# A change to a kernel

A Trainium2 kernel in raw Bass. Each change is traced through the code before it is run; then its result is given, and at the end why.

## The inputs

The reference program's inputs, by name, type and shape:

~~~text
L0_attn_x: float32 [4, 512, 256]
L0_attn_Wq: float32 [256, 256]
L0_attn_Wk: float32 [256, 256]
L0_attn_Wv: float32 [256, 256]
L0_attn_Wo: float32 [256, 256]
L0_ffn_gate_w: float32 [16, 256]
L0_ffn_expert_gate_up: float32 [16, 352, 256]
L0_ffn_expert_down: float32 [16, 256, 176]
L0_ffn_shared_gate_up: float32 [1408, 256]
L0_ffn_shared_down: float32 [256, 704]
L0_ffn_shared_gate_vec: float32 [1, 256]
~~~

## The kernel

This version passes the check below. Parts that the changes do not touch are left out, as marked.

~~~python
import math
from contextlib import ExitStack
import concourse.bass as bass
from concourse import mybir
P = 128
B, S, D = 4, 512, 256
H, DH = 16, 16
TB = S // P
NT = B * TB
KT = D // P
E, K, I, SI = 16, 4, 176, 704
EPS = 1e-5
SLOTS = 6
SR = SLOTS * DH
MR = 3
QR = SR + MR
OCT = 8
QUAD = 4
GC = E + 1
GU = 2 * KT * P
SH = -(-SI // P)
FHALF = SI % P
LCOLS = KT * 2 * I + D
SCOLS = LCOLS + D
WCOLS = SCOLS + LCOLS
PAGES = (B * S * K - E) // P + E
TWO_ONES = 1.0 + 0x3F80 / 2 ** 23
ORDER_S = [0, B - 1, 1, 2]
XROW = D + E + 1
XIN, YOUT, ACCS = 12, 6, 3
PACE = 2
PACE_FROM = 2
TAILS = 3
WARM = 18
SPLIT = 4
ROUTED = ("eprob", "prob", "count", "more", "same", "crest", "comb", "mask16", "top", "big")
SLOTTED = ("key", "cmp", "rank")
COUNTED = ("cst", "cst16", "before", "pages", "fresh", "place", "ends", "delta", "idx")
COUNTED_AT = 26432
PARTS = (slice(0, NT - TB), slice(NT - TB, NT))
ZPAGES, ZACC, ZEROS = 10, 5, 17
NEG = -1e30
FINAL = (PARTS[0].stop * P * K - E) // P + E - 1
EARLY, RING, KEPT, HELD = 9, 5, 4, 6
FIRST_AT = (69, 70, 72, 73, 75, 78)
SECOND_AT = (71, 72, 73, 74, 77, 79)
LOOK_AT = (73, 74, 75, 76)
GROUPS = (slice(0, 4), slice(4, 8), slice(8, 12), slice(12, 14), slice(14, 16))
ALU = mybir.AluOpType
ACT = mybir.ActivationFunctionType
AX = mybir.AxisListType
# ... lines 52 to 54 left out
SLOTS_OF = {0: (0, 0, 0, 1, 2, 1), 1: (1, 2, 0, 0, 0, 1)}
MAXU = [(0, 0, 8, 4), (1, 0, 4, 2), (1, 4, 4, 2)] + [(i, h, 2, 1) for i in (2, 3) for h in range(0, OCT, 2)]
SCU = [(0, 0, 2), (0, 2, 2), (1, 0, 2), (1, 2, 2), (2, 0, 4), (3, 0, 4)]
SC_LAST = [1, 3, 4, 5]
A_USERS = {"max": "D", "mturn": "A", "score": "A", "norm": "D", "turn1": "AD"}
P_USERS = {"turn": "AD", "blk": "D", "pair": "D", "v": "A"}
M_USERS = {"wo": "A", "turn2": "AD", "logit": "A", "lturn": "D"}
P_KINDS = {"xn", "turn", "blk", "v", "rot", "high", "split", "mid", "hput", "mput"}
M_KINDS = {"wo", "stat", "mscale", "add", "xn2", "turn2", "logit", "lturn"}
def second_half(item):
    return item[0] in ("score", "pv", "copy", "norm") and item[1] >= QUAD // 2 or item == ("turn1", 1)
def users_of(item):
    return A_USERS.get(item[0]) or M_USERS.get(item[0]) or P_USERS.get(item[0], "")
def apart(eng):
    eng.nop(nofuse=True)
ORDER = [
# ... lines 71 to 87 left out
P_ORDER = [
# ... lines 89 to 93 left out
AP_ORDER = [
# ... lines 95 to 109 left out
AM_ORDER = [
# ... lines 111 to 123 left out
T_ORDER = [
# ... lines 125 to 130 left out
class Segment:
    def __init__(self, items, start, past):
# ... lines 133 to 147 left out
        self.total = n
    def at(self, kind, item):
        return self.start[kind] + self.upto[item][kind]
    def used(self, who, item):
        return self.at(self.index[item][0] + who, item)
    def after(self):
        return {k: self.start[k] + self.total[k] for k in self.total}
FREE = {"a": 0, "aA": 1, "aD": 1, "p": 0, "pA": 0, "pD": 0}
A_RING, P_RING = 3, 1
def segments():
    start, out = FREE, []
    past = None
    for items in [P_ORDER, AP_ORDER] + [ORDER] * (B - 2) + [AM_ORDER, T_ORDER]:
        seg = past = Segment(items, start, past)
        start = seg.after()
        out.append(seg)
    return out
def attention_block(nc, t, x_in, wqkv_in, wpair_in, wo_in, gw_in, rope_in, ids_in, wsh_in, cst_in, cst16_in):
    with ExitStack() as ctx:
        def sb(name, shape, dt=F32):
            return ctx.enter_context(nc.sbuf_tensor(name, shape, dt))
        def sem(name):
            return ctx.enter_context(nc.semaphore(name))
        a_ps = ctx.enter_context(nc.psum_tensor("a_ps", [P, A_RING, 2, 512], F32))
        a16 = a_ps[:].rearrange("p r b n -> p r (b n)").bitcast(BF16)
        p_ps = ctx.enter_context(nc.psum_tensor("p_ps", [P, P_RING, 512], F32))
        att_ps = ctx.enter_context(nc.psum_tensor("att_ps", [P, 512], F32))
# ... lines 175 to 184 left out
        QT = sb("QT", [P, 2, H, S], BF16)
        KTt = sb("KTt", [P, 2, H, S], BF16)
        V = sb("V", [P, TB, H, 2 * DH])
# ... lines 188 to 237 left out
        def own(p, c):
            return c % 2 if p else c
        def xn_at(p, s):
            return xns[s % 2 if p else s]
# ... lines 242 to 292 left out
        def ring_of(seg, item):
            return seg.index[item][0]
        def place(seg, item):
            r = unit(seg, item)
            return p_ps[:, r, :] if ring_of(seg, item) == "p" else a_ps[:, r, 0, :]
        def wait_act(eng, seg, item):
            eng.wait_ge(act_used[ring_of(seg, item)], seg.used("A", item))
        def wait_dve(eng, seg, item):
            eng.wait_ge(dve_used[ring_of(seg, item)], seg.used("D", item))
        def unit(seg, item):
            ring, n = seg.index[item]
            return (seg.start[ring] + n) % (A_RING if ring == "a" else P_RING)
        def wait_unit(eng, seg, item):
            ring = seg.index[item][0]
            eng.wait_ge(ready[ring], seg.at(ring, item))
        def lay(eng, c, p, part):
            if p == 0:
                to = KTt if c % 2 else QT
                for s in range(SLOTS):
                    if SLOTS_OF[c % 2][s] == part:
                        eng.dma_start(to[s:SR:SLOTS, 0, c // 2 * OCT:(c // 2 + 1) * OCT], parted[c][:, part]
                                      ).then_inc(put_in[c // 2], 16)
                return
            to = KTt if c >= 2 else QT
            for s in range(SLOTS):
                if SLOTS_OF[c // 2][s] == part:
                    eng.dma_start(to[s + SLOTS * (c % 2):SR:2 * SLOTS, p % 2], parts[:, c % 2, part]).then_inc(put_in[c % 2], 16)
        def run(eng, emit):
            for n, seg in enumerate(segments()):
                p = n if n < B else None
                m = n - 2 if n > 1 else None
                for item in seg.items:
                    if item[0] == "late":
                        emit(seg.past, item[1:], None, 0, None)
                        continue
                    a = n - 2 if second_half(item) else n - 1 if n > 0 else None
                    emit(seg, item, a, p, m)
        def heads(ap):
            return ap.rearrange("p (h d) -> p h d", d=DH)
        @block.sync
        def _(sp):
# ... lines 334 to 347 left out
            def zero(j):
                rows = slice(j * ZPAGES * P, min(PAGES, (j + 1) * ZPAGES) * P)
                half = t["acc"][1 + j // 4]
                tiles = slice(j % 4 * ZACC * P, min(NT + 1, (j % 4 + 1) * ZACC) * P)
                for to, n in ((t["xs"][rows, :], XROW), (half[tiles, :], D)):
                    count = to.shape[0] // P
                    sp.dma_start(to.rearrange("(n p) d -> p n d", p=P),
                                 zeros[:, 0:n].unsqueeze(1).to_broadcast([P, count, n])).then_inc(t["xs_zeroed"], 16)
            def emit(seg, item, a, p, m):
                kind = item[0]
                if kind == "mturn":
                    g = item[1]
                    sp.wait_ge(a_act, seg.at("aA", item))
                    for part in range(MR):
                        sp.dma_start(QT[SR + part:SR + part + 1, a % 2, g * OCT:(g + 1) * OCT, :],
# ... lines 363 to 367 left out
                elif kind == "hput":
                    c = item[1]
                    sp.wait_ge(high_ready, p * 4 + c + 1)
                    if p >= 2:
                        sp.wait_ge(a_ready, seg.at("a", ("score", QUAD - 1, len(SCU) - 1)))
                    lay(sp, c, p, 0)
                elif kind == "mput":
# ... lines 375 to 379 left out
                elif kind == "consts":
                    sp.wait_ge(v_moved, B)
                    for j in range(1, SH):
                        sp.dma_start(t["raw_w"][:, j - 1], wsh_in[j]).then_inc(t["raw_in"][j], 16)
                    sp.wait_ge(a_dve, seg.past.at("aD", ("lturn",)))
                    sp.dma_start(t["cst"][:], cst_in).then_inc(t["cst_in"], 16)
                    sp.dma_start(t["cst16"][:], cst16_in).then_inc(t["cst_in"], 16)
# ... lines 387 to 389 left out
        def _(pool):
            def scales(n):
                c = slice(n * TB, (n + 1) * TB)
                pool.wait_ge(var_ready, n + 1)
                pool.tensor_scalar(rs[:, c], mv[:, c, 1], EPS, None, ALU.add).then_inc(scale_step, 1)
                pool.tensor_scalar(neg[:, c], mv[:, c, 0], -1.0, None, ALU.mult).then_inc(scale_step, 1)
                pool.wait_ge(scale_step, 2 * n + 1)
                pool.tensor_tensor(rs[:, c], rs[:, c], power[:, 0:TB], ALU.pow).then_inc(root_step, 1)
                pool.wait_ge(root_step, n + 1)
                pool.wait_ge(scale_step, 2 * n + 2)
                pool.tensor_tensor(shift[:, c], neg[:, c], rs[:, c], ALU.mult).then_inc(root_ready, 1)
# ... lines 401 to 420 left out
            def numbers():
                pool.wait_ge(ids_in_sem, 16)
                pool.wait_ge(zeros_set, 1)
                pool.tensor_copy(zeros[:, XROW - 1:XROW].bitcast(mybir.dt.int32), ids[:, NT:NT + 1]).then_inc(zeros_set, 1)
                pool.tensor_copy(xrow[:, :, XROW - 1].bitcast(mybir.dt.int32), ids[:, 0:NT]).then_inc(zeros_set, 1)
            def emit(seg, item, a, p, m):
                kind = item[0]
# ... lines 428 to 454 left out
                elif kind == "score":
                    q, u = item[1:]
                    j, h0, nh = SCU[u]
                    pool.wait_ge(a_act, seg.at("aA", item))
                    w = S - j * P
                    pr = probs[:, (q * len(SCU) + u) % 4, 0:nh * w].rearrange("p (h n) -> p h n", h=nh)[:, :, 0:P]
# ... lines 461 to 466 left out
        def _(act):
# ... lines 468 to 471 left out
            def emit(seg, item, a, p, m):
# ... lines 473 to 542 left out
                elif kind == "score":
# ... lines 544 to 548 left out
                    if old >= 0:
                        act.wait_ge(pv_done, old // len(SCU) * TB + SCU[old % len(SCU)][0] + 1)
                    src = a_ps[:, unit(seg, item)]
                    dst = probs[:, (q * len(SCU) + u) % 4, 0:nh * w]
# ... lines 553 to 582 left out
        def _(dve):
            x_all = t["x"]
            dve.nop(nofuse=True).then_inc(a_dve, 1)
            def statistics(n):
                tiles = range(n * TB, (n + 1) * TB)
                dve.wait_ge(x_in_sem[n], 32 if n == 1 else 16)
                for i in tiles:
                    ins = nc.vector.bn_stats(stats[:, i, :], x_all[:, i, :])
                ins.then_inc(stat_step, 1)
                dve.wait_ge(stat_step, n + 1)
                for i in tiles:
                    ins = nc.vector.bn_aggr(mv[:, i, :], stats[:, i, :])
                ins.then_inc(var_ready, 1)
            def weights_low(lo, staging, hi):
                nc.vector.tensor_tensor(lo, staging, hi.bitcast(F32), ALU.subtract).then_inc(w_lo, 1)
            statistics(0)
            def moments(rows, before):
                for s in range(TB):
                    ins = nc.vector.bn_stats(mstats[:, s, :], rows[:, s, :])
                ins.then_inc(mstep, 1)
                dve.wait_ge(mstep, before + 1)
                for s in range(TB):
                    ins = nc.vector.bn_aggr(mmv[:, s, :], mstats[:, s, :])
                ins.then_inc(mvar_ready, 1)
            def emit(seg, item, a, p, m):
# ... lines 608 to 670 left out
                elif kind == "msplit":
                    g = item[1]
                    o = slice(g * OCT, (g + 1) * OCT)
                    base = (a * 2 + g) * 3
                    dve.wait_ge(a_dve, seg.at("aD", ("max", g, len(MAXU) - 1)))
                    nc.vector.tensor_copy(nparts[:, :, g, 0, :], nmax[:, :, o]).then_inc(nparts_step, 1)
                    dve.wait_ge(nparts_step, base + 1)
# ... lines 678 to 696 left out
                elif kind == "turn1":
                    dve.wait_ge(a_act, seg.at("aA", item))
                    k = item[1]
                    nc.vector.tensor_tensor(attT_lo[:, k, :], a_ps[:, unit(seg, item), 0, :],
                                            attT_hi[:, k, :].bitcast(F32), ALU.subtract).then_inc(a_dve, 1)
                elif kind == "stat":
                    dve.wait_ge(a_act, seg.at("aA", ("wo",)))
                    moments(mix, m * 3)
                elif kind == "add":
# ... lines 706 to 710 left out
                elif kind == "turn2":
                    dve.wait_ge(a_act, seg.at("aA", item))
                    nc.vector.tensor_tensor(x2T_lo[:], a_ps[:, unit(seg, item)], x2T_hi[:].bitcast(F32),
                                            ALU.subtract).then_inc(a_dve, 1)
# ... lines 715 to 718 left out
                elif kind == "route":
                    dve.wait_ge(a_dve, seg.past.at("aD", ("lturn",)))
                    next(routing)
                elif kind == "combine":
# ... lines 723 to 730 left out
        def _(pe):
# ... lines 732 to 735 left out
            def take(seg, item):
                ring, n = seg.index[item]
                size = A_RING if ring == "a" else P_RING
                used = {"A": a_act if ring == "a" else p_act, "D": a_dve if ring == "a" else p_dve}
                first, n = (seg, n - size) if n >= size else (seg.past, n - size)
                if first and first.order[ring]:
                    old = first.order[ring][n]
                    for who in users_of(old):
                        pe.wait_ge(used[who], first.at(ring + who, old))
                return unit(seg, item)
            def emit(seg, item, a, p, m):
# ... lines 747 to 839 left out
                elif kind == "pv":
                    q, j = item[1:]
                    pe.wait_ge(masked, (a * QUAD + q) * len(SCU) + SC_LAST[j] + 1)
                    if j == 0:
                        if q == 0:
# ... lines 845 to 863 left out
                elif kind == "turn1":
                    k = item[1]
                    pe.wait_ge(a_dve, seg.at("aD", ("norm", 2 * k + 1)))
                    r = take(seg, item)
                    for s in range(TB):
# ... lines 869 to 871 left out
                elif kind == "wo":
                    pe.wait_ge(a_dve, seg.at("aD", ("turn1", 1)))
                    r = take(seg, item)
                    for s in range(TB):
# ... lines 876 to 889 left out
                elif kind == "logit":
                    pe.wait_ge(a_dve, seg.at("aD", ("turn2",)))
                    r = take(seg, item)
                    for k in range(KT):
# ... lines 894 to 900 left out
                elif kind == "lturn":
                    pe.wait_ge(a_act, seg.at("aA", ("logit",)))
                    r = take(seg, item)
                    for s in range(TB):
# ... lines 905 to 908 left out
def products(nc, out, left, right, first, last):
    for i, (l, r) in enumerate(((0, 0), (0, 1), (1, 0))):
        ins = nc.tensor.matmul(out, left[l], right[r], start=first and i == 0, stop=last and i == 2)
    return ins
def exponentials(nc, act, t, part):
    o = PARTS[part]
    logit, eprob = t["logit"], t["eprob"]
    act.wait_ge(t["centred"], part + 1)
    nc.scalar.activation(eprob[:, o, E:GC], logit[:, o, E:GC], ACT.Exp, scale=-1.0).then_inc(t["exp_ready"], 1)
    nc.scalar.activation(eprob[:, o, 0:E], eprob[:, o, 0:E], ACT.Exp).then_inc(t["exp_ready"], 1)
def linked(dve, t):
    def link(ins):
        t["links"] += 1
        ins.then_inc(t["step_done"], 1)
        dve.wait_ge(t["step_done"], t["links"])
    return link
def route(nc, dve, t, link, part):
# ... lines 926 to 929 left out
    wide = [P, o.stop - o.start, E]
    def over(ap):
        return ap.unsqueeze(2).to_broadcast(wide)
    link(nc.vector.tensor_reduce(big[:, 0, o], logit[:, o, 0:E], AX.X, ALU.max))
    nc.vector.tensor_tensor(eprob[:, o, 0:E], logit[:, o, 0:E], over(big[:, 0, o]),
# ... lines 935 to 966 left out
def combination(nc, t, link, part):
    xrow = t["xrow"]
    prob, more, crest, big = t["prob"], t["more"], t["crest"], t["big"]
    o = PARTS[part]
    wide = [P, o.stop - o.start, E]
    def over(ap):
        return ap.unsqueeze(2).to_broadcast(wide)
    link(nc.vector.tensor_tensor(crest[:, o, 0:E], more[:, o], prob[:, o], ALU.mult))
    link(nc.vector.tensor_reduce(big[:, 0, o], crest[:, o, 0:E], AX.X, ALU.add))
    link(nc.vector.reciprocal(big[:, 1, o], big[:, 0, o]))
    link(nc.vector.tensor_tensor(xrow[:, o, D:D + E], crest[:, o, 0:E], over(big[:, 1, o]), ALU.mult))
    yield
# ... lines 979 to 992 left out
def filled(nc, dve, t, link, part, counts):
    cst, cmp, pages = t["cst"], t["cmp"], t["pages"]
    cn = counts.unsqueeze(2).to_broadcast([P, E, E])
    marks = cst[:, 0:E].unsqueeze(1).to_broadcast([P, E, E])
    dve.wait_ge(t["cst_in"], 32)
    link(nc.vector.tensor_tensor(cmp[:], cn, marks, ALU.is_gt))
    link(nc.vector.tensor_reduce(pages[:, part, :], cmp[:], AX.X, ALU.add))
def ahead(nc, t, link, to, counts):
    cmp, before = t["cmp"], t["before"]
    link(nc.vector.tensor_tensor(cmp[:], before[:], counts.unsqueeze(1).to_broadcast([P, E, E]), ALU.mult))
    yield
    link(nc.vector.tensor_reduce(to, cmp[:], AX.X, ALU.add))
def chosen_slots(nc, t, link, part):
    top, key, idx = t["top"], t["key"], t["idx"]
    o = PARTS[part]
    for i in range(o.start, o.stop):
        ins = nc.vector.max(top[:, i, :], key[:, i, :])
    link(ins)
    nc.vector.tensor_scalar(idx[:, o, :], top[:, o, 0:K], -1.0, None, ALU.add).then_inc(t["idx_ready"], 1)
def first_slots(nc, dve, t, link, rank0):
    cst, cmp, before, pages, rank = (t[k] for k in ("cst", "cmp", "before", "pages", "rank"))
# ... lines 1014 to 1039 left out
def ffn_block(nc, t, wsh_in, wex_in, out):
    with ExitStack() as ctx:
        def sb(name, shape, dt=F32):
            return ctx.enter_context(nc.sbuf_tensor(name, shape, dt))
        def sem(name):
            return ctx.enter_context(nc.semaphore(name))
        def pb(name, shape):
            return ctx.enter_context(nc.psum_tensor(name, shape, F32))
# ... lines 1048 to 1055 left out
        ctx.enter_context(nc.sbuf_tensor("choice", [P, t["choice_bytes"]], mybir.dt.uint8))
# ... lines 1057 to 1067 left out
        early = (w_top - nc.sbuf_base) // (WCOLS * 4)
        ctx.enter_context(nc.sbuf_tensor("w_rest", [P, w_top - nc.sbuf_base], mybir.dt.uint8))
        raw_w = t["raw_w"]
        tails = t["raw0"][:].rearrange("p (r n) -> p r n", r=TAILS)
        yst = nc.alloc_sbuf_tensor_at("yst", [P, 2, TB, D], F32, offset=t["w_base"])
        w_all = nc.alloc_sbuf_tensor_at("w_all", [P, E, WCOLS], F32R, offset=t["w_base"])
        ring = [nc.alloc_sbuf_tensor_at(f"ring{i}", [P, ACCS, D], F32, offset=w_top + i * ACCS * D * 4)
                for i in range(RING - 2)]
        ring.append(nc.alloc_sbuf_tensor_at("ring_raw", [P, ACCS, D], F32, offset=t["w_base"] - (GU + D) * 4))
        total = nc.alloc_sbuf_tensor_at("total", [P, NT, D], F32, offset=t["w_base"])
        added = nc.alloc_sbuf_tensor_at("added", [P, ACCS - 1, NT, D], F32, offset=t["w_base"] + NT * D * 4)
        at = t["row_base"]
        xin = nc.alloc_sbuf_tensor_at("xin", [P, XIN, XROW], F32, offset=at)
        at += -(-XIN * XROW * 4 // 32) * 32
        xT_hi = nc.alloc_sbuf_tensor_at("rxT_hi", [P, 2, KT, P], F32R, offset=at)
        xT_lo = nc.alloc_sbuf_tensor_at("rxT_lo", [P, 2, KT, P], F32R, offset=at + 2 * D * 4)
        assert at + 4 * D * 4 <= t["row_base"] + NT * XROW * 4
        late = sb("late", [P, 3, TB, E])
        assert nc.sbuf_base == t["chosen_base"]
        ctx.enter_context(nc.sbuf_tensor("chosen", [P, t["chosen_bytes"]], mybir.dt.uint8))
        more, comb, key, cmp, rank = t["more"], t["comb"], t["key"], t["cmp"], t["rank"]
        hT_hi = sb("hT_hi", [P, 2, 2, P], F32R)
        hT_lo = sb("hT_lo", [P, 2, 2, P], F32R)
        yout = sb("yout", [P, YOUT, D])
        wsel = sb("wsel", [P, 4, 2])
        picked = sb("picked", [P, 2, 2, E])
        onehot = sb("onehot", [P, PAGES, E], BF16)
        rsilu = sb("rsilu", [P, 2, I])
        h = sb("h", [P, 2, 2 * P])
        assert nc.sbuf_base == t["counted_base"]
        ctx.enter_context(nc.sbuf_tensor("counted", [P, t["counted_bytes"]], mybir.dt.uint8))
        cst, before, pages, fresh, place, ends, delta, idx = (t[k] for k in COUNTED if k != "cst16")
        mstats = sb("fmstats", [P, TB, 6])
        mmv = sb("fmmv", [P, TB, 2])
        mrs = sb("fmrs", [P, TB])
        mneg = sb("fmneg", [P, TB])
        mshift = sb("fmshift", [P, TB])
        cnt = sb("cnt", [P, E])
        order = sb("order", [P, E])
        order_i = sb("order_i", [1, E], mybir.dt.int32)
        tbl = sb("tbl", [P, 4])
        tbl16 = sb("tbl16", [P, P], BF16)
        tab = sb("tab", [1, P], mybir.dt.int32)
        stats = sb("ystats", [P, NT, 6])
        mv = sb("ymv", [P, NT, 2])
        rs = sb("yrs", [P, NT])
        shift = sb("yshift", [P, NT])
        power = sb("ypower", [P, TB])
        scrap = sb("scrap", [P, TB])
        spare = sb("spare", [P, ACCS - 1, D])
        wo_ready = sem("wo_ready")
        mix_copied = sem("mix_copied")
        fm_step = sem("fm_step")
        fm_var = sem("fm_var")
        fm_eps = sem("fm_eps")
        fm_root = sem("fm_root")
        fm_normed = sem("fm_normed")
        fm_shift = sem("fm_shift")
        fm_scaled = sem("fm_scaled")
        fm_added = sem("fm_added")
        x2_turned = sem("x2_turned")
        x2_hi = sem("x2_hi")
        x2_lo = sem("x2_lo")
        logT_ready = sem("logT_ready")
        logT_copied = sem("logT_copied")
        logit_turned = sem("logit_turned")
        logit_ready = sem("logit_ready")
        tbl_ready = sem("tbl_ready")
        tab_turned = sem("tab_turned")
# ... lines 1137 to 1157 left out
        order_ready = sem("order_ready")
        xin_in = [sem(f"xin_in{i}") for i in range(XIN)]
        r_turned = sem("r_turned")
        r_xhi = sem("r_xhi")
        r_xlo = sem("r_xlo")
# ... lines 1163 to 1169 left out
        r_y = sem("r_y")
        r_sel = sem("r_sel")
        y_added = [sem(f"y_added{i}") for i in range(ACCS)]
        early_in = [sem(f"early_in{i}") for i in range(RING)]
        rest_in = sem("rest_in")
        total_in = [sem(f"total_in{a}") for a in range(ACCS)]
        early_summed = sem("early_summed")
        kept_summed = sem("kept_summed")
# ... lines 1178 to 1187 left out
        NSTEP = B * SH
        LATE_X = 4
        TURN_L, RANK1, TABLE = 5, 10, 14
        NORM_AT = (0, 5)
        NEXT_X = {LATE_X: 1, 9: 2, 16: 3}
        block = ctx.enter_context(nc.Block())
        def fetched(i, a):
            c = i % RING
            if c < RING - 1:
                return ring[c][:, a, :]
            return spare[:, a - 1, :] if a else before[:].rearrange("p a b -> p (a b)")
        def kept(i):
            return (m_ps, m_ps, up_ps, up_ps)[i][:, 1 - i % 2 if i < 2 else i % 2, D:2 * D]
        BY_PE = {6: 2, 7: 2, 8: 4, 11: 4, 12: 5, 13: 5, 14: 6, 15: 6}
        pe_places = dict(zip(BY_PE, [gate_ps[:, j, k * D:(k + 1) * D] for j in range(2) for k in range(2)]
                             + [y_ps[:, j, :] for j in range(TB)]))
        def summed(i):
            if i < KEPT:
                return kept(i)
            if i < HELD:
                return fetched(i, 0)
            return pe_places[i] if i in BY_PE else total[:, i, :]
        def part_of(i, a):
            if i < EARLY:
                return fetched(i, a)
            return added[:, a - 1, i, :] if a else total[:, i, :]
        @block.sync
        def _(sp):
            def expert(k):
                if k == 0:
                    sp.wait_ge(slo_done, SH)
                if k >= TAILS:
                    sp.wait_ge(w_ready, k - TAILS + 1)
                src = wex_in[bass.ds(which[k], 1)].rearrange("o p n -> (o p) n")
                lane = expert_in[k % TAILS]
                sp.dma_start(w_all[:, E - 1 - k, SCOLS:WCOLS].bitcast(F32), src[:, 0:LCOLS]).then_inc(lane, 16)
                sp.dma_start(tails[:, k % TAILS, :], src[:, LCOLS:SCOLS]).then_inc(lane, 16)
            def store_shared(i):
                sp.wait_ge(y_copied, i + 1)
                b = ORDER_S[i]
                sp.dma_start(acc[0][b * S:(b + 1) * S, :].rearrange("(n p) d -> p n d", p=P),
                             yst[:, i % 2]).then_inc(ysh_stored[i % 2], 16)
            store_shared(0)
            sp.wait_ge(order_ready, 1)
            which = []
            for k in range(0, E, 8):
                which.extend(nc.values_load_multi_w_load_instructions(
                    order_i[0:1, k:k + 8], engines=[mybir.EngineType.SP], min_val=0, max_val=E - 1)[1])
            for k in range(early):
                if k == TAILS:
                    store_shared(1)
                    store_shared(2)
                expert(k)
            for i in range(PACE):
                sp.wait_ge(scattered[i], 16 * (NT * K // PACE))
            sp.wait_ge(x2_turned, B)
            def load_page(q):
                if q >= XIN:
                    sp.wait_ge(y_added[(q - XIN) % ACCS], 16 * ((q - XIN) // ACCS + 1))
                sp.dma_start(xin[:, q % XIN, :], xs[q * P:(q + 1) * P, :]).then_inc(xin_in[q % XIN], 16)
            def load_early(i):
                for a in range(ACCS):
                    sp.dma_start(fetched(i, a), acc[a][i * P:(i + 1) * P, :]).then_inc(early_in[i % RING], 16)
            for q in range(XIN):
                load_page(q)
            store_shared(B - 1)
            sp.wait_ge(down_done, NSTEP)
            sp.wait_ge(tab_ready, 1)
            for i in range(2):
                sp.wait_ge(ysh_stored[i], 16 * (B // 2))
            for k in range(early, early + TAILS):
                expert(k)
            for q in range(XIN, PAGES):
                load_page(q)
                k = early + TAILS + (q - SPLIT - XIN) // 2
                if q >= SPLIT + XIN and (q - SPLIT) % 2 == 0 and k < E:
                    expert(k)
                if FINAL + XIN <= q < FINAL + XIN + RING:
                    load_early(q - FINAL - XIN)
            for i in range(RING, EARLY):
                sp.wait_ge(kept_summed, i - RING + 1)
                load_early(i)
            sp.wait_ge(r_down, PAGES)
            def load_rest(a, tiles, landed):
                to = added[:, a - 1] if a else total
                sp.dma_start(to[:, tiles, :], acc[a][tiles.start * P:tiles.stop * P, :].rearrange(
                    "(n p) d -> p n d", p=P)).then_inc(landed, 16)
            for a in range(ACCS):
                load_rest(a, slice(EARLY, PARTS[0].stop), rest_in)
            for a in (1, 2, 0):
                sp.wait_ge(y_added[a], 16 * len(range(a, PAGES, ACCS)))
                load_rest(a, PARTS[1], total_in[a])
            for g, tiles in enumerate(GROUPS):
                sp.wait_ge(y_out, g + 1)
                sp.dma_start(out[:, tiles, :], total[:, tiles, :]).then_inc(out_stored, 16)
            sp.wait_ge(out_stored, 16 * len(GROUPS))
        @block.gpsimd
        def _(pool):
# ... lines 1286 to 1288 left out
            def root(n, var_sem, var, eps_sem, root_sem, to):
                pool.wait_ge(var_sem, n + 1)
                pool.tensor_scalar(to, var, EPS, None, ALU.add).then_inc(eps_sem, 1)
                pool.wait_ge(eps_sem, n + 1)
                pool.tensor_tensor(to, to, power[:, 0:to.shape[1]], ALU.pow).then_inc(root_sem, 1)
            def late_norm(n):
                if n:
                    pool.wait_ge(fm_scaled, 1)
                root(n, fm_var, mmv[:, :, 1], fm_eps, fm_root, mrs[:])
                pool.tensor_scalar(mneg[:], mmv[:, :, 0], -1.0, None, ALU.mult).then_inc(fm_root, 1)
                pool.wait_ge(fm_root, 2 * n + 2)
                pool.tensor_tensor(mshift[:], mneg[:], mrs[:], ALU.mult).then_inc(fm_shift, 1)
            pool.wait_ge(t["xs_zeroed"], 16 * ZEROS)
            for part in range(2):
# ... lines 1303 to 1305 left out
                for i in range(PARTS[part].start, PARTS[part].stop):
                    for k in range(K):
                        n = i * K + k
                        if n in NORM_AT:
                            late_norm(NORM_AT.index(n))
                        step, event = divmod(PACE_FROM + n * 15 // 16, 3)
                        pool.wait_ge((gate_ready, hid_done, down_done)[event], step + 1)
                        pool.indirect_dma_start(
                            out=xs[:, :], out_offset=bass.IndirectOffsetOnAxis(ap=idx[:, i, k:k + 1], axis=0),
                            in_=xrow[:, i, :], in_offset=None, bounds_check=PAGES * P - 1,
                            oob_is_err=False).then_inc(scattered[n % PACE], 16)
            for i in range(2):
                pool.wait_ge(ysh_stored[i], 16 * (B // 2))
            for p in range(PAGES):
                a = p % ACCS
                pool.wait_ge(r_y, p + 1)
                if p >= ACCS:
                    pool.wait_ge(y_added[a], 16 * (p // ACCS))
                pool.indirect_dma_start(
                    out=acc[a][:, :], out_offset=bass.IndirectOffsetOnAxis(
                        ap=xin[:, p % XIN, XROW - 1:XROW].bitcast(mybir.dt.uint32), axis=0),
                    in_=yout[:, p % YOUT, :], in_offset=None, bounds_check=(NT + 1) * P - 1,
                    oob_is_err=True, compute_op=ALU.add).then_inc(y_added[a], 16)
            for g, tiles in enumerate(GROUPS):
                pool.wait_ge(y_var, g + 1)
                pool.tensor_tensor(rs[:, tiles], rs[:, tiles], power[:, 0:tiles.stop - tiles.start],
                                   ALU.pow).then_inc(y_root, 1)
        @block.scalar
        def _(act):
            def shared_high(i):
                act.wait_ge(raw_in[i], 16)
                nc.scalar.copy(sw_hi[:, i, :], raw[i]).then_inc(shi_done, 1)
            def expert_high(k):
                act.wait_ge(expert_in[k % TAILS], 32 * (k // TAILS + 1))
                s = E - 1 - k
                nc.scalar.copy(w_all[:, s, 0:LCOLS], w_all[:, s, SCOLS:WCOLS].bitcast(F32)).then_inc(ehalf_done, 1)
            def expert_tail_high(k):
                nc.scalar.copy(w_all[:, E - 1 - k, LCOLS:SCOLS], tails[:, k % TAILS, :]).then_inc(ehi_done, 1)
            def x2_high(i):
                act.wait_ge(x2_turned, i + 1)
                if i >= 2:
                    act.wait_ge(gate_ready, (i - 1) * SH)
                nc.scalar.copy(x2T_hi[:, i % 2], m_ps[:]).then_inc(x2_hi, 1)
# ... lines 1349 to 1355 left out
            def late_rows(n):
                act.wait_ge(fm_shift, n + 1)
                if n:
                    act.wait_ge(fm_added, 1)
                for s in range(TB):
                    src = x_all[:, last_rows.start + s, :] if n else mix[:, s, :]
                    dst = xrow[:, last_rows.start + s, 0:D] if n else mix[:, s, :]
                    ins = nc.scalar.activation(dst, src, ACT.Identity, bias=mshift[:, s:s + 1], scale=mrs[:, s:s + 1])
                ins.then_inc(fm_normed if n else fm_scaled, 1)
            def activate(n):
                act.wait_ge(gate_ready, n + 1)
                rows = slice(0, FHALF if n % SH == SH - 1 else P)
                nc.scalar.activation(silu[rows, n % 2, :], gate_ps[rows, n % 2, :], ACT.Silu).then_inc(silu_done, 1)
            def rows_high(q):
                if q < PAGES:
                    act.wait_ge(r_turned, q + 1)
                    if q >= 2:
                        act.wait_ge(r_gu, q - 1)
                    nc.scalar.copy(xT_hi[:, q % 2], m_ps[:, q % 2, 0:D].rearrange("p (k n) -> p k n", k=KT)
                                   ).then_inc(r_xhi, 1)
# ... lines 1376 to 1408 left out
            rows_high(1)
            for p in range(PAGES + 2):
                if 0 <= p < PAGES:
                    act.wait_ge(r_gu, p + 1)
                    if p >= 2:
# ... lines 1414 to 1416 left out
                q = p - 1
                if 0 <= q < PAGES:
                    act.wait_ge(r_hturned, q + 1)
                    if q >= 2:
# ... lines 1421 to 1423 left out
                q = p - 2
                if 0 <= q < PAGES:
                    act.wait_ge(r_down, q + 1)
                    act.wait_ge(r_sel, q // 2 + 1)
                    if q >= YOUT:
                        act.wait_ge(y_added[(q - YOUT) % ACCS], 16 * ((q - YOUT) // ACCS + 1))
                    nc.scalar.activation(yout[:, q % YOUT, :], y_ps[:, q % 2 * 2, :], ACT.Copy,
                                         scale=wsel[:, q // 2 % 4, q % 2:q % 2 + 1]).then_inc(r_y, 1)
# ... lines 1432 to 1444 left out
        def _(dve):
            link = linked(dve, t)
            rank1 = m_ps[:, 1, 0:(TB + 1) * E].rearrange("p (n e) -> p n e", e=E)
            def expert_order():
                link(nc.vector.tensor_scalar(place[:], place[:], 1.0, None, ALU.add))
                ones_to = cst[:, E + 1:2 * E + 1]
                link(nc.vector.tensor_tensor(cmp[:], place[:].unsqueeze(1).to_broadcast([P, E, E]),
                                             ones_to.unsqueeze(2).to_broadcast([P, E, E]), ALU.is_equal))
                link(nc.vector.tensor_tensor(cmp[:], cmp[:], ones_to.unsqueeze(1).to_broadcast([P, E, E]), ALU.mult))
                link(nc.vector.tensor_reduce(order[:], cmp[:], AX.X, ALU.add))
                nc.vector.tensor_scalar(order_i[:], order[0:1, :], -1.0, None, ALU.add).then_inc(order_ready, 1)
                yield
            def last_slots():
                o = PARTS[1]
                n = o.stop - o.start
                flat = [P, n, E]
                def each(ap):
                    return ap.unsqueeze(1).to_broadcast(flat)
                dve.wait_ge(t["rank_ready"], 2)
                nc.vector.tensor_copy(rank[:, 1, 0:TB + 1], rank1).then_inc(rank_read, 1)
                dve.wait_ge(rank_read, 2)
                nc.vector.tensor_tensor(late[:, 0], rank[:, 1, 0:n, :], each(rank[:, 0, NT - TB, :]), ALU.add)
                nc.vector.tensor_scalar(delta[:, 1, :], pages[:, 0, :], float(P), None, ALU.mult)
                link(nc.vector.tensor_tensor(cnt[:], rank[:, 0, NT - TB, :], rank[:, 1, n, :], ALU.add))
                nc.vector.tensor_tensor(late[:, 1], late[:, 0], each(delta[:, 1, :]), ALU.is_lt)
                filled(nc, dve, t, link, 1, cnt[:])
                link(nc.vector.tensor_tensor(pages[:, 1, :], pages[:, 1, :], pages[:, 0, :], ALU.subtract))
# ... lines 1472 to 1478 left out
                yield
                nc.vector.tensor_tensor(late[:, 1], late[:, 1], each(delta[:, 2, :]), ALU.mult)
                link(nc.vector.tensor_tensor(late[:, 2], late[:, 0], each(delta[:, 1, :]), ALU.add))
                link(nc.vector.tensor_tensor(late[:, 2], late[:, 2], late[:, 1], ALU.add))
                link(nc.vector.tensor_tensor(key[:, o], late[:, 2], more[:, o], ALU.mult))
                chosen_slots(nc, t, link, 1)
                yield
            def table():
# ... lines 1487 to 1496 left out
                nc.vector.tensor_copy(tab[:], m_ps[0:1, 0, 0:P])
                nc.vector.tensor_tensor(onehot[:], m_ps[:, 0, 0:PAGES].unsqueeze(2).to_broadcast([P, PAGES, E]),
                                        place[:].unsqueeze(1).to_broadcast([P, PAGES, E]), ALU.is_equal
                                        ).then_inc(tab_ready, 1)
                yield
            def after_attention():
                def moments(rows, n):
                    for s in range(TB):
                        ins = nc.vector.bn_stats(mstats[:, s, :], rows[:, s, :])
                    ins.then_inc(fm_step, 1)
                    dve.wait_ge(fm_step, n)
                    for s in range(TB):
                        ins = nc.vector.bn_aggr(mmv[:, s, :], mstats[:, s, :])
                    ins.then_inc(fm_var, 1)
# ... lines 1511 to 1520 left out
            def x2_low(i):
                dve.wait_ge(x2_hi, i + 1)
                nc.vector.tensor_tensor(x2T_lo[:, i % 2], m_ps[:], x2T_hi[:, i % 2].bitcast(F32),
                                        ALU.subtract).then_inc(x2_lo, 1)
            def expert_low(k):
                s = E - 1 - k
                dve.wait_ge(ehalf_done, k + 1)
                nc.vector.tensor_tensor(w_all[:, s, SCOLS:WCOLS], w_all[:, s, SCOLS:WCOLS].bitcast(F32),
                                        w_all[:, s, 0:LCOLS].bitcast(F32), ALU.subtract).then_inc(emain_done, 1)
            def expert_tail_low(k):
                s = E - 1 - k
                dve.wait_ge(ehi_done, k + 1)
                dve.wait_ge(emain_done, k + 1)
                nc.vector.tensor_tensor(w_all[64:P, s, LCOLS:SCOLS], tails[64:P, k % TAILS, :],
                                        w_all[64:P, s, LCOLS:SCOLS].bitcast(F32), ALU.subtract).then_inc(w_ready, 1)
            def hidden(n):
                dve.wait_ge(silu_done, n + 1)
                if n % SH == SH - 1:
                    nc.vector.tensor_tensor(hid[0:FHALF, n % 2, :], silu[0:FHALF, n % 2, :],
                                            gate_ps[FHALF:P, n % 2, :], ALU.mult).then_inc(hid_done, 1)
                else:
                    dve.wait_ge(up_ready, n // SH * (SH - 1) + n % SH + 1)
                    nc.vector.tensor_tensor(hid[:, n % 2, :], silu[:, n % 2, :], up_ps[:, n % 2, :],
                                            ALU.mult).then_inc(hid_done, 1)
            mixing, routing_last = after_attention(), route(nc, dve, t, link, 1)
            slots0, slots1, tabling, ordering = t["slots0"], last_slots(), table(), expert_order()
            def shared_low(j):
                dve.wait_ge(shi_done, j + 1)
                nc.vector.tensor_tensor(sw_lo[:, j, :], raw[j], sw_hi[:, j, :].bitcast(F32),
                                        ALU.subtract).then_inc(slo_done, 1)
# ... lines 1551 to 1587 left out
            def add_first(i):
                dve.wait_ge(early_in[i % RING], 16 * ACCS * (i // RING + 1))
                nc.vector.tensor_tensor(fetched(i, 0), fetched(i, 0), fetched(i, 1), ALU.add).then_inc(early_summed, 1)
            def add_second(i):
                dve.wait_ge(early_summed, i + 1)
                nc.vector.tensor_tensor(summed(i), fetched(i, 0), fetched(i, 2), ALU.add).then_inc(kept_summed, 1)
            def look(i):
                if i < HELD:
                    dve.wait_ge(kept_summed, i + 1)
                nc.vector.bn_stats(stats[:, i, :], summed(i)).then_inc(c_step, 1)
            def rows_low(q):
                if q < PAGES:
                    dve.wait_ge(r_xhi, q + 1)
                    for i in range(KEPT // 2):
                        if q - 2 == SECOND_AT[i]:
                            add_second(i)
                        if q - 2 == LOOK_AT[i]:
                            look(i)
                    nc.vector.tensor_tensor(xT_lo[:, q % 2], m_ps[:, q % 2, 0:D].rearrange("p (k n) -> p k n", k=KT),
                                            xT_hi[:, q % 2].bitcast(F32), ALU.subtract).then_inc(r_xlo, 1)
            def select(m):
                pages_of = range(2 * m, min(2 * m + 2, PAGES))
                n = len(pages_of)
                for q in pages_of:
                    dve.wait_ge(xin_in[q % XIN], 16 * (q // XIN + 1))
                if m >= 4:
                    dve.wait_ge(r_y, 2 * m - 6)
                at = 2 * m % XIN
                link(nc.vector.tensor_tensor(picked[:, m % 2, 0:n], xin[:, at:at + n, D:D + E],
                                             onehot[:, 2 * m:2 * m + n, :], ALU.mult))
                nc.vector.tensor_reduce(wsel[:, m % 4, 0:n], picked[:, m % 2, 0:n], AX.X, ALU.add).then_inc(r_sel, 1)
            rows_low(0)
            rows_low(1)
            for p in range(PAGES + 1):
                if 0 <= p < PAGES:
                    dve.wait_ge(r_silu, p + 1)
                    if p >= 2:
                        dve.wait_ge(r_hturned, p - 1)
                    else:
                        dve.wait_ge(h_zeroed, 2)
                    nc.vector.tensor_tensor(h[:, p % 2, 0:I], rsilu[:, p % 2, :], gate_ps[:, p % 2, I:2 * I], ALU.mult)
                    nc.vector.tensor_tensor(h[:, p % 2, P + 64:I + 64], rsilu[:, p % 2, P:I],
                                            gate_ps[:, p % 2, I + P:2 * I], ALU.mult).then_inc(r_h, 1)
                rows_low(p + 2)
                q = p - 1
                if 0 <= q < PAGES:
                    dve.wait_ge(r_hhi, q + 1)
                    for i in range(KEPT // 2, KEPT):
                        if p == SECOND_AT[i]:
# ... lines 1637 to 1639 left out
                    nc.vector.tensor_tensor(hT_lo[:, q % 2], up_ps[:, q % 2, 0:D].rearrange("p (k n) -> p k n", k=2),
                                            hT_hi[:, q % 2].bitcast(F32), ALU.subtract).then_inc(r_hlo, 1)
                if p >= 0 and p % 2 == 0 and p < PAGES:
                    select(p // 2)
                k = early + (p - SPLIT - 3) // 2
# ... lines 1645 to 1653 left out
            def gathered(g):
                tiles = GROUPS[g]
                for i in range(max(tiles.start, KEPT), tiles.stop):
                    if i in BY_PE:
                        dve.wait_ge(pe_summed, BY_PE[i])
                    look(i)
                dve.wait_ge(c_step, tiles.stop)
                for i in range(tiles.start, tiles.stop):
                    ins = nc.vector.bn_aggr(mv[:, i, :], stats[:, i, :])
                ins.then_inc(y_step, 1)
                dve.wait_ge(y_step, g + 1)
                nc.vector.tensor_scalar(rs[:, tiles], mv[:, tiles, 1], EPS, None, ALU.add).then_inc(y_var, 1)
            def added_up(i):
                dve.wait_ge(rest_in, 16 * ACCS)
                for a in range(1, ACCS):
                    link(nc.vector.tensor_tensor(total[:, i, :], total[:, i, :], part_of(i, a), ALU.add))
            def shifted(g):
                tiles = GROUPS[g]
                dve.wait_ge(y_root, g + 1)
                nc.vector.scalar_tensor_tensor(out=shift[:, tiles], in0=mv[:, tiles, 0], scalar=-1.0, in1=rs[:, tiles],
                                               op0=ALU.mult, op1=ALU.mult).then_inc(y_shift, 1)
            def finish(g):
                tiles = GROUPS[g]
                dve.wait_ge(y_scaled, g + 1)
                nc.vector.tensor_tensor(total[:, tiles, :], total[:, tiles, :], x_all[:, tiles, :],
                                        ALU.add).then_inc(y_out, 1)
# ... lines 1680 to 1697 left out
        def _(pe):
            def turn_x2(i):
                b = ORDER_S[i]
                for s in range(TB):
                    for k in range(KT):
                        ins = nc.tensor.transpose(m_ps[:, k, s * P:(s + 1) * P],
                                                  xrow[:, b * TB + s, k * P:(k + 1) * P], ident[:])
                ins.then_inc(x2_turned, 1)
# ... lines 1706 to 1713 left out
            def gate_up(n):
                i, j = n // SH, n % SH
                if j == 0:
                    pe.wait_ge(x2_lo, i + 1)
                if i == 0:
                    pe.wait_ge(slo_done, j + 1)
                for half, ps in ((0, gate_ps), (1, up_ps))[0:1 if j == SH - 1 else 2]:
                    for c in range(KT):
                        cols = slice((half * KT + c) * P, (half * KT + c + 1) * P)
                        ins = products(nc, ps[:, n % 2, :], (sw_hi[:, j, cols], sw_lo[:, j, cols]),
                                       (x2T_hi[:, i % 2, c, :], x2T_lo[:, i % 2, c, :]), c == 0, c == KT - 1)
                    ins.then_inc(up_ready if half else gate_ready, 1)
            def turn_in(p):
                pe.wait_ge(xin_in[p % XIN], 16 * (p // XIN + 1))
                if p >= 2:
                    pe.wait_ge(r_xlo, p - 1)
                for k in range(KT):
                    ins = nc.tensor.transpose(m_ps[:, p % 2, k * P:(k + 1) * P], xin[:, p % XIN, k * P:(k + 1) * P],
                                              ident[:])
                ins.then_inc(r_turned, 1)
            gate_up(0)
            for n in range(NSTEP):
# ... lines 1736 to 1786 left out
            def weights(p, a, n):
                return w_all[:, bass.ds(E - needed[p], 1), a:a + n].rearrange("p o n -> p (o n)")
            for p in range(PAGES + 2):
                if p % 8 == 0 and p < PAGES:
                    needed.extend(nc.values_load_multi_w_load_instructions(
# ... lines 1792 to 1825 left out
            def identity(i, a, start):
                return nc.tensor.matmul(pe_places[i], ident[:], part_of(i, a), start=start, stop=a == 0,
                                        skip_group_check=True)
            for i in (6, 7, 8, 11):
                if i < EARLY:
                    pe.wait_ge(early_in[i % RING], 16 * ACCS * (i // RING + 1))
                else:
                    pe.wait_ge(rest_in, 16 * ACCS)
                for a in (1, 2, 0):
                    ins = identity(i, a, a == 1)
                ins.then_inc(pe_summed, 1)
            pe.wait_ge(r_y, PAGES)
            for a in (1, 2, 0):
                pe.wait_ge(total_in[a], 16)
# ... lines 1840 to 1843 left out
def build(nc, x, wqkv, wpair, wo, gw, rope, ids, wsh, wex, cst, cst16, out):
    with ExitStack() as ctx:
        def sb(name, shape, dt=F32):
            return ctx.enter_context(nc.sbuf_tensor(name, shape, dt))
# ... lines 1848 to 1853 left out
        t["xs"] = nc.dram_tensor("xs_dram", (PAGES * P, XROW), F32, kind="Internal").ap()
        t["acc"] = [nc.dram_tensor(f"acc{i}_dram", ((NT + 1) * P, D), F32, kind="Internal").ap() for i in range(ACCS)]
        t["xs_zeroed"] = ctx.enter_context(nc.semaphore("xs_zeroed"))
        t["raw0_in"] = ctx.enter_context(nc.semaphore("raw0_in"))
# ... lines 1858 to 1865 left out
        t["raw_in"] = [t["raw0_in"]] + [ctx.enter_context(nc.semaphore(f"raw_in{j}")) for j in range(1, SH)]
# ... lines 1867 to 1879 left out
        for name in ("centred", "exp_ready", "sig_ready", "mask_ready", "step_done", "cst_in", "rank_ready", "rank_read",
                     "idx_ready", "count_zeroed", "out_stored"):
            t[name] = ctx.enter_context(nc.semaphore(name))
        attention_block(nc, t, x, wqkv, wpair, wo, gw, rope, ids, wsh, cst, cst16)
        ffn_block(nc, t, wsh, wex, out)
def kernel(L0_attn_x, L0_attn_Wq, L0_attn_Wk, L0_attn_Wv, L0_attn_Wo, L0_ffn_gate_w, L0_ffn_expert_gate_up,
# ... lines 1886 to 1889 left out
    def tiles_of_rows(a, n):
        return np.ascontiguousarray(a.reshape(n, P, -1).transpose(1, 0, 2))
    x = tiles_of_rows(np.asarray(L0_attn_x).reshape(B * S, D), NT)
    def by_pairs(w):
        return w.reshape(D, H, DH // 2, 2).transpose(0, 3, 2, 1).reshape(D, D)
    wqkv = tiles_of_rows(np.concatenate([by_pairs(np.asarray(L0_attn_Wq).T), by_pairs(np.asarray(L0_attn_Wk).T),
                                         np.asarray(L0_attn_Wv).T], axis=1), KT)
    def by_groups(w):
        w = w.reshape(D, 2, OCT, DH // 2, 2).transpose(0, 1, 3, 4, 2)
        return np.stack([w, w[:, :, :, ::-1]], axis=2).reshape(D, 2, 2, P)
# ... lines 1900 to 1941 left out
    for name, a in (("x", x), ("wqkv", wqkv), ("wpair", wpair), ("wo", wo), ("gw", gw), ("rope", rope), ("ids", ids), ("wsh", wsh), ("wex", wex),
                    ("cst", cst), ("cst16", cst16)):
        arrays[f"in_{name}_dram"] = a
        args[name] = nc.dram_tensor(f"in_{name}_dram", a.shape, mybir.dt.from_np(a.dtype), kind="ExternalInput").ap()
    out = nc.dram_tensor("out_dram", (P, NT, D), F32, kind="ExternalOutput").ap()
# ... lines 1947 to 1951 left out
~~~

## The check

Each version is built for the chip and then run in the instruction-level simulator with its race detector on. The run must end, and the outputs must be finite and agree with the reference within bounds. A version can fail by a data race, a semaphore race, a deadlock, NaN or inf, wrong values, a read of memory that it has not written, or a refusal by the build. The simulator fills memory that was never written with NaN and refuses most reads of bytes that still belong to an earlier tile.

## Change 1, to the kernel above

~~~diff
--- before.py
+++ after.py
@@ -1083,6 +1083,7 @@
         xT_lo = nc.alloc_sbuf_tensor_at("rxT_lo", [P, 2, KT, P], F32R, offset=at + 2 * D * 4)
         assert at + 4 * D * 4 <= t["row_base"] + NT * XROW * 4
         late = sb("late", [P, 3, TB, E])
+        row_of = late[:].rearrange("p a b e -> p (a b e)")
         assert nc.sbuf_base == t["chosen_base"]
         ctx.enter_context(nc.sbuf_tensor("chosen", [P, t["chosen_bytes"]], mybir.dt.uint8))
         more, comb, key, cmp, rank = t["more"], t["comb"], t["key"], t["cmp"], t["rank"]
@@ -1243,7 +1244,8 @@
             sp.wait_ge(x2_turned, B)
             def load_page(q):
                 if q >= XIN:
-                    sp.wait_ge(y_added[(q - XIN) % ACCS], 16 * ((q - XIN) // ACCS + 1))
+                    sp.wait_ge(r_turned, q - XIN + 1)
+                    sp.wait_ge(r_sel, (q - XIN) // 2 + 1)
                 sp.dma_start(xin[:, q % XIN, :], xs[q * P:(q + 1) * P, :]).then_inc(xin_in[q % XIN], 16)
             def load_early(i):
                 for a in range(ACCS):
@@ -1262,8 +1264,10 @@
                 k = early + TAILS + (q - SPLIT - XIN) // 2
                 if q >= SPLIT + XIN and (q - SPLIT) % 2 == 0 and k < E:
                     expert(k)
-                if FINAL + XIN <= q < FINAL + XIN + RING:
-                    load_early(q - FINAL - XIN)
+            for a in range(ACCS):
+                sp.wait_ge(y_added[a], 16 * len(range(a, FINAL + 1, ACCS)))
+            for i in range(RING):
+                load_early(i)
             for i in range(RING, EARLY):
                 sp.wait_ge(kept_summed, i - RING + 1)
                 load_early(i)
@@ -1323,7 +1327,7 @@
                     pool.wait_ge(y_added[a], 16 * (p // ACCS))
                 pool.indirect_dma_start(
                     out=acc[a][:, :], out_offset=bass.IndirectOffsetOnAxis(
-                        ap=xin[:, p % XIN, XROW - 1:XROW].bitcast(mybir.dt.uint32), axis=0),
+                        ap=row_of[:, p:p + 1].bitcast(mybir.dt.uint32), axis=0),
                     in_=yout[:, p % YOUT, :], in_offset=None, bounds_check=(NT + 1) * P - 1,
                     oob_is_err=True, compute_op=ALU.add).then_inc(y_added[a], 16)
             for g, tiles in enumerate(GROUPS):
@@ -1615,6 +1619,8 @@
                 at = 2 * m % XIN
                 link(nc.vector.tensor_tensor(picked[:, m % 2, 0:n], xin[:, at:at + n, D:D + E],
                                              onehot[:, 2 * m:2 * m + n, :], ALU.mult))
+                nc.vector.tensor_copy(row_of[:, 2 * m:2 * m + n].bitcast(mybir.dt.int32),
+                                      xin[:, at:at + n, XROW - 1].bitcast(mybir.dt.int32))
                 nc.vector.tensor_reduce(wsel[:, m % 4, 0:n], picked[:, m % 2, 0:n], AX.X, ALU.add).then_inc(r_sel, 1)
             rows_low(0)
             rows_low(1)
~~~

### Trace

1. Hunks, in order.
 - Hunk 1: new name `row_of`, a flat view [P, 192] of `late` ([P, 3, 4, 16] F32, 768 bytes per partition).
 - Hunk 2: `load_page(q)` for q >= 12 drops the `y_added` wait and takes `r_turned` and `r_sel` waits; it touches the `xin` slot q % 12.
 - Hunk 3: `load_early(0..4)` leaves the page loop and comes after it, behind three `y_added` waits; it touches `ring`, `spare`, `before`, `early_in`.
 - Hunk 4: the accumulating scatter takes its offsets from `row_of[:, p:p+1]` instead of `xin`.
 - Hunk 5: `select(m)` gains a `tensor_copy` from `xin[..., XROW - 1]` to `row_of[:, 2m:2m+n]`, between the `picked` product and the `r_sel` reduce.

2. Constants. `PAGES` = (8192 - 16) // 128 + 16 = 63 + 16 = 79. `FINAL` = (6144 - 16) // 128 + 15 = 47 + 15 = 62. `row_of` columns 0..78 are used out of 192, so the index stays in the view. The last trip of `select` is m = 39 with n = 1 and at = 78 % 12 = 6. For m = 5, at = 10 and n = 2, so at + n = 12 ends exactly at `XIN`.

3. Are the new operands legal? The copy is SBUF to SBUF on VectorE, int32 on both sides. `numbers()` already bitcasts a strided `xrow[:, :, XROW - 1]` the same way. Offsets start on 4-byte boundaries. A copy int32 to int32 of small row numbers keeps them exact. The scatter offset is a [P, 1] uint32 view. Nothing is refused here.

4. Is a slot of `xin` reloaded too soon? Its printed readers for page q - 12 are the transposes of `turn_in`, ending in `ins.then_inc(r_turned, 1)`, and `select`'s product and copy, before the `r_sel` increment. For q = 12: `r_turned >= 1`, `r_sel >= 1`. For q = 45: page 33, `r_turned >= 34`, `r_sel >= 17`, and m = 16 covers pages 32 and 33. For q = 78: page 66, `r_turned >= 67`, `r_sel >= 34`, m = 33 covers 66 and 67. The scatter no longer reads `xin`. The copy carries no increment of its own, but the reduce follows it on the same queue, and the Trainium skill's TensorE page gives VectorE as strict FIFO; `bn_stats` loops in this kernel likewise signal only on their last instruction. The page reload is covered.

5. Does the scatter see its row numbers? Pool waits `r_y >= p + 1`; `act` gives that increment after `act.wait_ge(r_sel, q // 2 + 1)`; `r_sel` follows the copy. So write of column p, then `r_sel`, then `r_y`, then the Pool read. The producer side is ordered.

6. Can the new waits hang? DVE first needs early data at p = 69 (`FIRST_AT[0]`), in left-out lines that presumably call `add_first(0)`. SP's last page load needs `r_sel` = 34, given at p = 66 of DVE's loop. The early waits ask `y_added[a] >= 16 * 21` for each a (63 pages over 3), i.e. pages 0..62. Page 62 needs `act`'s trip p = 64, well before 69. No cycle appears in the printed lines.

7. Who else owns the bytes of `late`? The allocation runs: `ctx.enter_context(nc.sbuf_tensor("w_rest", [P, w_top - nc.sbuf_base], mybir.dt.uint8))` moves the base to `w_top`. After it come only `alloc_sbuf_tensor_at` calls, at explicit offsets, until `late = sb("late", [P, 3, TB, E])`. So `late` begins at `w_top` and covers `w_top` .. `w_top + 768`. The ring is `offset=w_top + i * ACCS * D * 4` for i = 0..2, 3072 bytes each. `ring[0]` thus covers `w_top` .. `w_top + 3072`. Its first part, `fetched(0, 0)` = `ring[0][:, 0, :]`, is 1024 bytes from `w_top`, and holds all of `row_of[:, 0:79]` (316 bytes).

8. Was this overlap harmless before? Printed uses of `late` are in `last_slots`, on DVE, whose results lead to slot indexes and the scatter of rows into `xs`. SP waits all `scattered` counts before it loads any page. The early loads came much later, at q = 74 onward. So `late` was dead by the time the ring was filled. The change makes part of `late` live until the scatter of page 78.

9. Is `row_of` finished with when `load_early(0)` is issued? Trace SP at the end. It issues page 78 after `r_sel >= 34`, then waits `y_added` for pages 0..62, then runs `sp.dma_start(fetched(i, a), acc[a][...])` with i = 0, a = 0. This writes all 256 columns, including columns 63..78.
 - Pool at p = 63..78 still reads `row_of[:, p:p+1]`. SP's waits cover completion of pages up to 62 only.
 - DVE's `select(34)` at p = 68 writes columns 68 and 69. SP has waited for `r_sel` 34 only, which is m = 33, and page 62's scatter needs only `r_sel` 32. No printed wait places the DMA after or before `select(34)`.
 - `select(35)`..`select(39)` at p = 70..78 write columns 70..78 of the slot where `add_first(0)` keeps a partial sum.

10. Could a DVE wait order the pairs? The one wait on this DMA is `dve.wait_ge(early_in[i % RING], ...)` in `add_first`, at p = 69 or so by `FIRST_AT`. Even if it orders the later copies after the DMA, column 68 at p = 68 precedes that wait and remains unordered against the DMA. The Pool read of column 63 waits only on `r_y` >= 64 and `y_added[0]` >= 336; neither depends on `early_in[0]`, and SP waits for nothing of page 63. So at least these two accesses race with the DMA write.

11. What would the values be? If the DMA lands first, the scatter of page 63 on a chip takes F32 sum bits as a row number. If `row_of` is written later, 16 or fewer columns of tile 0's sum are spoilt. Both are consequences of the same unordered pair, and which appears depends on timing.

12. Remaining place: do early loads read finished DRAM? Tiles 0..4 are among `PARTS[0]`, and `FINAL` marks its last page; the `y_added` waits cover pages 0..62 on all three accumulators. The five loads all stand behind the same bound that the first of them had. Nothing new arises.

13. Weighing: the reload waits, the scatter's producer chain and the hang question come out clean. The failure rests on `row_of` sharing bytes with `ring[0]`, while `load_early(0)` waits only for page 62. Columns 63..78 are still in use, and no wait stands between the DMA write and the Pool read of column 63 or the copy at p = 68. The unordered pair exists whatever the timing, while a bad row number or a spoilt sum needs a particular one. The forecast is that the race detector reports a data race on these SBUF bytes first.

Verdict before the run: it fails with a data race (chance of passing: 4 in 100).

### Result

The version failed with a data race.

~~~text
RaceCondition: Single-core race (core 0)
WRITE(ring0_3966) without proper synchronization with prior op READ(late) that updates y_added0 to 352, but this WRITE only waited on y_added0 >= 336. The current op is SDMA packets on HWDGE queue of SP (qSPDynamicHW) engines 0,1,2,3,4,5,6,7,8,9,10,11,12,13,14,15 (#270 on engine 0).
Prior Instruction I-5180 :  PL DMACopy out=[dt.float32@acc0_dram_set:[[256, 2176], [1, 256]]] in=[dt.float32@yout_set+768:[[1536, 128], [1, 256]], dt.uint32@late_set+63:[[192, 128], [1, 1]], R[Pool_val_2175_5178]] queue=qPoolDynamic mode=Copy oob_is_err=True cce_op=AluOpType.add single_packet=False ant_dge_precooked=False  update:S[y_added0]+=16
Current Instruction I-4530 :  SP DMACopy wait:S[y_added2]>=336 out=[dt.float32@ring0_3966_set:[[768, 128], [1, 256]]] in=[dt.float32@acc0_dram_set:[[256, 128], [1, 256]]] queue=qSPDynamicHW mode=Copy oob_is_err=True cce_op=AluOpType.bypass single_packet=False ant_dge_precooked=True  update:S[early_in0]+=16
Prior Instruction Traceback:
  File 
~~~

## Trying a fix

Steps 9 and 10 found it: `READ(late)`, taking `y_added0` to 352, is page 63's scatter; `WRITE(ring0_3966)` is `load_early(0)`, which waited for 336, page 60 on that accumulator. `row_of` needs bytes outside the ring; later loads would starve `add_first(0)`. The traceback is cut.

~~~diff
--- before.py
+++ after.py
@@ -1082,7 +1082,8 @@
         xT_hi = nc.alloc_sbuf_tensor_at("rxT_hi", [P, 2, KT, P], F32R, offset=at)
         xT_lo = nc.alloc_sbuf_tensor_at("rxT_lo", [P, 2, KT, P], F32R, offset=at + 2 * D * 4)
-        assert at + 4 * D * 4 <= t["row_base"] + NT * XROW * 4
+        HOLD = 64
+        row_of = nc.alloc_sbuf_tensor_at("row_of", [P, HOLD], F32, offset=at + 4 * D * 4)
+        assert at + 4 * D * 4 + HOLD * 4 <= t["row_base"] + NT * XROW * 4
         late = sb("late", [P, 3, TB, E])
-        row_of = late[:].rearrange("p a b e -> p (a b e)")
         assert nc.sbuf_base == t["chosen_base"]
         ctx.enter_context(nc.sbuf_tensor("chosen", [P, t["chosen_bytes"]], mybir.dt.uint8))
@@ -1328,5 +1329,5 @@
                 pool.indirect_dma_start(
                     out=acc[a][:, :], out_offset=bass.IndirectOffsetOnAxis(
-                        ap=row_of[:, p:p + 1].bitcast(mybir.dt.uint32), axis=0),
+                        ap=row_of[:, p % HOLD:p % HOLD + 1].bitcast(mybir.dt.uint32), axis=0),
                     in_=yout[:, p % YOUT, :], in_offset=None, bounds_check=(NT + 1) * P - 1,
                     oob_is_err=True, compute_op=ALU.add).then_inc(y_added[a], 16)
@@ -1620,5 +1621,5 @@
                 link(nc.vector.tensor_tensor(picked[:, m % 2, 0:n], xin[:, at:at + n, D:D + E],
                                              onehot[:, 2 * m:2 * m + n, :], ALU.mult))
-                nc.vector.tensor_copy(row_of[:, 2 * m:2 * m + n].bitcast(mybir.dt.int32),
+                nc.vector.tensor_copy(row_of[:, 2 * m % HOLD:2 * m % HOLD + n].bitcast(mybir.dt.int32),
                                       xin[:, at:at + n, XROW - 1].bitcast(mybir.dt.int32))
                 nc.vector.tensor_reduce(wsel[:, m % 4, 0:n], picked[:, m % 2, 0:n], AX.X, ALU.add).then_inc(r_sel, 1)
~~~

The row area holds 17472 bytes, `xin` takes 13120 and the transposed rows 4096, leaving exactly 256: 64 columns outside every ring slot. Old `xrow` readers finish before pages load. Column 0 returns at m = 32, where `r_y` >= 58 implies, through `act`, that page 51's scatter and earlier ones completed. The risk is a left-out tensor in that tail, or another conflict of the moved early loads hidden until now; the asserted bound makes the first unlikely. Chance of passing: 83 in 100.

The patched version passed the check.

The run confirms that moving `row_of` off `ring[0]` cures the fault, and that 64 columns, 15 of them used twice and already guarded by `r_y`, suffice in the simulator; it was not run on a chip. No wait was added and no part of the change was given up. That later loads "would starve `add_first(0)`" is likely, but it rests on left-out lines, as does `row_base` lying clear of the other ring slots.

## Why change 1 failed

The rule is that an overlay's first write has to be ordered after every access to the older data in the bytes under it, here by waits. It comes from the check's race report and from the architecture page of the Trainium skill, which calls unsynchronised access to one memory a real hazard. Before the change the printed uses of `late` ended in `last_slots`, long before the first early load at q = 74. A chip could use accumulator bits as row numbers (not run).

The trace in hindsight. The forecast was right. Steps 7, 9 and 10 decided it.

Step 11 says "consequences of the same unordered pair". There are at least two: the load against the Pool read, and the load against the DVE copy. Steps 11 and 13 also make wrong values a matter of timing alone. If `add_first(0)` runs at p = 69, as `FIRST_AT` suggests (the call is left out), `select(35)` at p = 70 overwrites columns 70 and 71 of tile 0's partial sum before `add_second(0)` reads it at p = 71, so that sum is spoilt whatever the timing. Step 10's "SP waits for nothing of page 63" is too wide: page 78's load waits for `r_turned >= 67` and `r_sel >= 34`, which cover page 63's transposes and its `select`; what SP does not wait for is page 63's scatter.

Step 6 leaned on left-out lines ("presumably"). The patched version keeps these waits and passed, which settles the reload and hang doubts for the simulator. The second pair, `select(34)` against the load, was not reported; the patched version has no such overlap, since `row_of` no longer lies under `ring[0]`.

To carry over. When a change parks longer-lived data in an existing buffer that looks finished, add up the addresses of every `alloc_sbuf_tensor_at` against it, and check that the overlay's first write waits for the last new access, read or write, not just for an earlier page.
